# A change to a kernel

A Trainium2 kernel in Tile for eight cores. Each change is traced through the code before it is run; then its result is given, and at the end why.

## The inputs

From the reference program:

~~~python
kernel_name = 'mk_macaron_d1_jaxref_r8_f62fdc'
~~~

The reference program's inputs, by name, type and shape, before any split over the cores:

~~~text
L0_attn_hidden_states: bfloat16 [8, 512, 128]
L0_attn_W_in: bfloat16 [128, 256]
L0_attn_W_xproj: bfloat16 [128, 40]
L0_attn_W_dt: bfloat16 [8, 128]
L0_attn_b_dt: bfloat16 [128]
L0_attn_A_log: bfloat16 [128, 16]
L0_attn_D: bfloat16 [128]
L0_attn_W_out: bfloat16 [256, 128]
L0_attn_K_x: bfloat16 [128, 1, 4]
L0_attn_b_x: bfloat16 [128]
L0_attn_K_z: bfloat16 [128, 1, 4]
L0_attn_b_z: bfloat16 [128]
L0_ffn_router_w: bfloat16 [16, 128]
L0_ffn_bias: bfloat16 [16]
L0_ffn_gate_w: bfloat16 [16, 128, 128]
L0_ffn_up_w: bfloat16 [16, 128, 128]
L0_ffn_down_w: bfloat16 [16, 128, 128]
L0_ffn_sh_gate_w: bfloat16 [128, 256]
L0_ffn_sh_up_w: bfloat16 [128, 256]
L0_ffn_sh_down_w: bfloat16 [256, 128]
~~~

## The kernel

This version passes the check below. Parts that the changes do not touch are left out, as marked.

~~~python
import numpy as np
from concourse import mybir, bass
from concourse.kernels.custom_comms.mesh import tile_mesh_allgather_device
F32 = mybir.dt.float32
F16 = mybir.dt.float16
BF16 = mybir.dt.bfloat16
I32 = mybir.dt.int32
ACT = mybir.ActivationFunctionType
ALU = mybir.AluOpType
AX = mybir.AxisListType
G8 = [list(range(8))]
P, L, H, NE, GN, W = 128, 512, 256, 16, 4, 258
def input_shard_spec():
    return {"L0_attn_hidden_states": (("core_a", "core_b", "hbm"), None, None)}
def kernel(tc, ins, outs):
# ... lines 16 to 22 left out
    V, Q, E = nc.vector, nc.gpsimd, mybir.EngineType
    with tc.sbuf_pool(name="w", bufs=1) as wp, tc.sbuf_pool(name="s", bufs=1) as sp, tc.sbuf_pool(
        name="r", bufs=2
    ) as rp, tc.psum_pool(name="ps", bufs=1) as pp:
        xin = wp.tile([P, 2, 2, P], BF16, name="xin")
# ... lines 28 to 30 left out
        id32 = wp.tile([P, P], F32, name="id32")
        idd = nc.inline_tensor(np.eye(P, dtype=np.float32), name="idd")
        nc.sync.dma_start(out=id32[:], in_=idd[:, :])
        rw = wp.tile([NE, P], BF16, name="rw")
        nc.scalar.dma_start(out=rw[:], in_=Fi("router_w")[:, :])
        alog = wp.tile([P, 16], BF16, name="alog")
        nc.gpsimd.dma_start(out=alog[:], in_=A("A_log")[:, :])
        biasb = wp.tile([P, NE], BF16, name="biasb")
        nc.gpsimd.dma_start(out=biasb[:], in_=Fi("bias")[:].partition_broadcast(P))
# ... lines 40 to 43 left out
        ltm = wp.tile([P, 4, 4], F32, name="ltm")
        nc.gpsimd.dma_start(out=ltm[:].rearrange("p a b -> p (a b)"), in_=ltd[:, :])
        gw = wp.tile([P, NE + 2, P], BF16, name="gw")
        uw = wp.tile([P, NE + 2, P], BF16, name="uw")
        dw = wp.tile([P, NE + 2, P], BF16, name="dw")
        nc.sync.dma_start(out=gw[:, 0:2], in_=Fi("sh_gate_w")[:, :].rearrange("d (s f) -> d s f", s=2))
        nc.sync.dma_start(out=uw[:, 0:2], in_=Fi("sh_up_w")[:, :].rearrange("d (s f) -> d s f", s=2))
        win = wp.tile([P, 256], BF16, name="win")
        for a in range(0, NE, 4):
            if a == 8:
                nc.sync.dma_start(out=win[:], in_=A("W_in")[:, :])
            nc.sync.dma_start(out=gw[:, a + 2 : a + 6], in_=Fi("gate_w")[a : a + 4].rearrange("e d f -> d e f"))
            nc.sync.dma_start(out=uw[:, a + 2 : a + 6], in_=Fi("up_w")[a : a + 4].rearrange("e d f -> d e f"))
        shd = wp.tile([P, 2, P], BF16, name="shd")
        nc.sync.dma_start(out=shd[:], in_=Fi("sh_down_w")[:, :].rearrange("(s f) d -> f s d", s=2))
        for a in range(0, NE, 8):
            nc.sync.dma_start(out=dw[:, a + 2 : a + 10], in_=Fi("down_w")[a : a + 8].rearrange("e d f -> d e f"))
        kb = wp.tile([P, 2, L], BF16, name="kb")
        nc.gpsimd.dma_start(out=kb[:, 0], in_=A("K_x")[:, :, :].rearrange("c o k -> (c o k)").partition_broadcast(P))
        nc.gpsimd.dma_start(out=kb[:, 1], in_=A("K_z")[:, :, :].rearrange("c o k -> (c o k)").partition_broadcast(P))
        wxp = wp.tile([P, 40], BF16, name="wxp")
        nc.sync.dma_start(out=wxp[:], in_=A("W_xproj")[:, :])
        wdt = wp.tile([8, P], BF16, name="wdt")
        nc.sync.dma_start(out=wdt[:], in_=A("W_dt")[:, :])
        wout = wp.tile([P, 2, P], BF16, name="wout")
        nc.sync.dma_start(out=wout[:], in_=A("W_out")[:, :].rearrange("(s c) d -> c s d", s=2))
        xex = wp.tile([2, P], BF16, name="xex")
        nc.sync.dma_start(out=xex[:], in_=A("hidden_states")[0, H : H + 2])
        vecs = wp.tile([P, 4], BF16, name="vecs")
        for i, k in enumerate(["b_x", "b_z", "b_dt", "D"]):
            nc.gpsimd.dma_start(out=vecs[:, i : i + 1], in_=A(k)[:].unsqueeze(1))
        with tc.manual_schedule(engines={E.PE, E.Activation, E.DVE, E.Pool}):
# ... lines 76 to 84 stand in the diff
            V.memset(mv1[:], 1.0)
            wts = [wp.tile([P, n, NE + 1], F32, name=f"wt{i}") for i, n in enumerate((4, 2, 2))]
            for w_ in wts:
                V.memset(w_[:, :, NE : NE + 1], 1e-20)
            idb = wp.tile([P, P], BF16, name="idb")
            rwT = wp.tile([P, NE], F32, name="rwT")
            biasp = wp.tile([P, NE], F32, name="biasp")
            id16 = wp.tile([P, P], F16, name="id16")
            aneg = wp.tile([P, 16], F32, name="aneg")
            pad = sp.tile([P, L + 4], F16, name="pad")
            Q.memset(pad[:], 0.0)
            db = [sp.tile([P, NE, W], F16, name=f"db{c}") for c in range(2)]
            dA = [sp.tile([P, NE, W], F16, name=f"dA{c}") for c in range(2)]
# ... lines 98 to 103 stand in the diff
                        fillers.pop(0)()
            def flush(fillers):
                while fillers:
# ... lines 107 to 127 stand in the diff
            def norm(dst, x, mv, rs):
                V.tensor_scalar(dst, x, mv[:, 0:1], rs, op0=ALU.subtract, op1=ALU.mult)
            def xpose(xn):
                pt = pp.tile([P, H], F32, tag="u", bufs=2, name="pt")
                for j in range(2):
                    nc.tensor.transpose(pt[:, j * P : (j + 1) * P], xn[j], id32[:])
                return pt
            def logits(x32, nt):
                lg = pp.tile([P, nt, NE], F32, tag="misc", bufs=2, name="lg")
                for j in range(nt):
                    nc.tensor.matmul(
                        lg[:, j], lhsT=x32[:, j * P : (j + 1) * P], rhs=rwT[:], start=(j == 0), stop=True,
                        skip_group_check=True,
                    )
                th = sp.tile([P, nt, NE], F32, tag=f"th{nt}", bufs=2, name="th")
                act(th[:], lg[:], ACT.Tanh, scale=0.5)
                return th
            def router(th, nt, c, wi):
                T = lambda shape, nm, dt=F32: sp.tile(shape, dt, tag=f"{nm}{nt}", bufs=2, name=nm)
                s = T([P, nt, NE], "s")
                V.scalar_tensor_tensor(
                    s[:], th[:], 0.5, biasp[:].unsqueeze(1).to_broadcast([P, nt, NE]), op0=ALU.mult, op1=ALU.add
                )
                sc = T([P, nt, NE], "sc")
                V.tensor_scalar(sc[:], th[:], 0.5, 0.5, op0=ALU.mult, op1=ALU.add)
                yield
                s4 = s[:].rearrange("p j (g a b) -> p (j g) a b", a=2, b=2)
# ... lines 155 to 157 left out
                V.tensor_tensor(sm[:], s4[:, :, :, 0], s4[:, :, :, 1], op=ALU.add)
                t1 = T([P, nt * 4], "t1")
                t2 = T([P, nt * 4], "t2")
                V.tensor_tensor(t1[:], mx[:, :, 0], mx[:, :, 1], op=ALU.add)
                V.tensor_tensor(t2[:], sm[:, :, 0], sm[:, :, 1], op=ALU.max)
                yield
                gs = T([P, nt, 4], "gs")
                V.tensor_tensor(gs[:].rearrange("p j g -> p (j g)"), t1[:], t2[:], op=ALU.max)
                yield
                cc = T([P, nt, 4, 2, 4], "cc")
                gj = gs[:].unsqueeze(2).to_broadcast([P, nt, 4, 4])
                gi = gs[:].unsqueeze(3).to_broadcast([P, nt, 4, 4])
                V.tensor_tensor(cc[:, :, :, 1], gj, gi, op=ALU.is_equal)
                V.tensor_tensor(cc[:, :, :, 0], gj, gi, op=ALU.is_gt)
                V.tensor_mul(cc[:, :, :, 1], cc[:, :, :, 1], ltm[:].unsqueeze(1).to_broadcast([P, nt, 4, 4]))
                yield
                rank = T([P, nt * 4], "rank")
                V.tensor_reduce(rank[:], cc[:].rearrange("p j g a h -> p (j g) (a h)"), axis=AX.X, op=ALU.add)
                yield
                ms = T([P, nt, NE], "ms")
                m4 = ms[:].rearrange("p j (g e) -> p (j g) e", e=4)
                V.scalar_tensor_tensor(
                    m4, rank[:].unsqueeze(2).to_broadcast([P, nt * 4, 4]), 1.5,
                    s[:].rearrange("p j (g e) -> p (j g) e", e=4), op0=ALU.is_lt, op1=ALU.mult,
                )
                em1 = T([P, nt * 4], "em1")
                V.tensor_scalar(em1[:], rank[:], 1.5, -1.0, op0=ALU.is_ge, op1=ALU.mult)
                yield
                V.tensor_add(m4, m4, em1[:].unsqueeze(2).to_broadcast([P, nt * 4, 4]))
                yield
# ... lines 188 to 191 left out
                yield
# ... lines 193 to 195 left out
                yield
                wt = wts[wi]
                V.scalar_tensor_tensor(wt[:, 0:nt, 0:NE], mr[:], -1.0e38, sc[:], op0=ALU.is_equal, op1=ALU.mult)
                yield
                den = T([P, nt], "den")
                V.tensor_reduce(den[:], wt[:, 0:nt], axis=AX.X, op=ALU.add)
                yield
                V.reciprocal(den[:], den[:])
                yield
                V.scalar_tensor_tensor(
                    c[:], wt[:, 0:nt, 0:NE], 1.25, den[:].unsqueeze(2).to_broadcast([P, nt, NE]), op0=ALU.mult, op1=ALU.mult
                )
            def c_rows(c, nt):
                ctp = pp.tile([NE, nt * P], F16, tag="misc", bufs=2, name="ctp")
                for j in range(nt):
                    nc.tensor.transpose(ctp[:, j * P : (j + 1) * P], c[:, j], id16[:])
                return ctp
            class Half:
                def __init__(self, xT, off, cb, c=None, j0=0, acc=None):
                    self.xT, self.off, self.cb, self.c, self.j0 = xT, off, cb, c, j0
                    self.h, self.u, self.g, self.a, self.p, self.acc = {}, {}, {}, {}, {}, acc
                def hu(self, q, part=3):
                    if part & 1:
                        self.h[q] = pp.tile([P, 2, H], F32, tag="h", bufs=2, name="hp")
                    if part & 2:
                        self.u[q] = pp.tile([P, 2, H], F32, tag="u", bufs=2, name="up")
                    for t, w in [(self.h[q], gw)] * (part & 1) + ([(self.u[q], uw)] if part & 2 else []):
                        for i in range(2):
                            nc.tensor.matmul(
                                t[:, i], lhsT=w[:, 2 * q + i], rhs=self.xT[:, self.off : self.off + H],
                                start=(i == 0), stop=True, skip_group_check=True,
                            )
                def sil(self, q):
                    self.g[q] = rp.tile([P, 2, H], F16, tag="g", bufs=10, name="g")
                    act(self.g[q][:], self.h[q][:], ACT.Silu)
                def ev(self, q):
                    t = rp.tile([P, 2, H], F16, tag="u16", bufs=9, name="u16")
                    nc.scalar.copy(t[:], self.u[q][:])
                    self.u[q] = t
                def pr(self, q, eng=None):
                    self.a[q] = rp.tile([P, 2, H], F16, tag="a", bufs=16, name="a")
                    (eng or V).tensor_mul(self.a[q][:], self.g[q][:], self.u[q][:])
                def cpe(self, q):
                    self.p[q] = pp.tile([P, 2, H], F32, tag="misc", bufs=2, name="cpe")
                    for i in range(2):
                        for j in range(2):
                            e = 2 * q - 2 + i
                            nc.tensor.matmul(
                                self.p[q][:, i, j * P : (j + 1) * P],
                                lhsT=self.c[:, self.j0 + j, e : e + 1].to_broadcast([P, P]), rhs=id16[:],
                                start=(i + j == 0), stop=True, skip_group_check=True,
                            )
                def cm(self, q, eng=None):
                    a2 = rp.tile([P, 2, H], F16, tag="a2", bufs=16, name="a2")
                    cv = self.p[q][:] if q in self.p else self.cb[:, 2 * q - 2 : 2 * q]
                    (eng or V).tensor_mul(a2[:], self.a[q][:], cv)
                    self.a[q] = a2
                def base(self, ident, res):
                    for j in range(2):
                        nc.tensor.matmul(
                            self.acc[:, j], lhsT=ident, rhs=res[:, j], start=(j == 0), stop=False,
                            skip_group_check=True,
                        )
                def dn(self, q):
                    for i in range(2):
                        for j in range(2):
                            nc.tensor.matmul(
# ... lines 263 to 268 stand in the diff
            rs0 = sp.tile([P, 4], F32, name="rs0")
            xn0 = sp.tile([P, 4, P], F32, name="xn0")
            for j in range(4):
                V.bn_stats(st0[:, j], xs[j])
            for j in range(4):
                V.bn_aggr(mv0[:, j], st0[:, j])
            V.tensor_copy(idb[:], id32[:])
            act(rs0[:], mv0[:, :, 1], ACT.Ln, bias=eps[:])
            act(rs0[:], rs0[:], ACT.Exp, scale=-0.5)
            act(aneg[:], alog[:], ACT.Exp)
            load("silu_and_others")
# ... lines 280 to 288 stand in the diff
                pt = xpose([xn0[:, 2 * h], xn0[:, 2 * h + 1]])
                V.tensor_copy(x32[:, h * H : (h + 1) * H], pt[:])
                nc.scalar.copy(xT[:, h * H : (h + 1) * H], pt[:])
            V.tensor_scalar(biasp[:], biasb[:], 0.5, None, op0=ALU.add)
            cb = sp.tile([P, 2, NE, H], F16, tag="cb", name="cb")
            c1 = sp.tile([P, 4, NE], F16, name="c1")
            accA = pp.tile([P, 3, P], F32, tag="acc0", name="accA")
            accB = pp.tile([P, 2, P], F32, tag="acc1", name="accB")
            FA = Half(xT, 0, cb[:, 0], c1, 0, accA)
            FB = Half(xT, H, cb[:, 1], c1, 2, accB)
            th = logits(x32, 4)
# ... lines 300 to 306 stand in the diff
            for _ in router(th, 4, c1, 0):
# ... lines 308 to 421 stand in the diff
            du = sp.tile([P, L], F16, name="du")
            st1 = sp.tile([P, 3, 6], F32, name="st1")
            for j in range(2):
                V.bn_stats(st1[:, j], accA[:, j])
            V.bn_stats(st1[0:2, 2], accA[0:2, 2])
            for j in range(2):
                V.bn_aggr(mv1[:, j], st1[:, j])
            V.bn_aggr(mv1[0:2, 2], st1[0:2, 2])
            rs1 = sp.tile([P, 3], F32, name="rs1")
# ... lines 431 to 456 stand in the diff
                    nc.tensor.matmul(
                        cp[:], lhsT=wk[:, h, k], rhs=pad[:, t0 + k : t0 + k + n], start=(k == 0), stop=(k == 3)
                    )
                return cp
            cu0 = conv(0, 0, H)
# ... lines 462 to 477 stand in the diff
                    V.tensor_copy(bc[:], bcp[:])
                else:
                    nc.scalar.copy(bc[:], bcp[:])
                bd = tc.dram_tile([32, H], F16, name=f"bd{c}")
                nc.sync.dma_start(out=bd[:, :], in_=bc[:])
                for n in range((16, 0)[c], (20, 4)[c]):
                    nc.sync.dma_start(out=bcb[c][:, n], in_=bc[n : n + 1, :].unsqueeze(1).to_broadcast([1, P, H]))
                for o in ((16,) if c else ()) + (4, 20, 8, 24, 12, 28):
                    nc.sync.dma_start(out=bcb[c][:, o : o + 4], in_=bd[o : o + 4, :].partition_broadcast(P))
            def proj(c):
                cs = slice(c * H, (c + 1) * H)
                vp = pp.tile([P, H], F32, tag="h", bufs=2, name="vp")
                nc.tensor.matmul(vp[:], lhsT=mdt[:], rhs=u[:, cs], start=True, stop=True)
                if c == 0:
                    bcp = pp.tile([32, H], F32, tag="u", bufs=2, name="bcp")
                    nc.tensor.matmul(bcp[:], lhsT=wxp[:, 8:40], rhs=u[:, cs], start=True, stop=True)
                    bc_out(0, bcp)
                act(dl[:, cs], vp[:], ACT.Softplus, bias=vec[:, 2:3])
                load(LNE)
            def oterm(c, src, w):
                for j in range(2):
                    nc.tensor.matmul(
# ... lines 500 to 515 stand in the diff
                bp = pp.tile([P, 2, H], F32, tag="misc", bufs=2, name="bp")
                for i in range(2):
                    nc.tensor.matmul(
                        bp[:, i], lhsT=wxp[:, 8 + n + i : 9 + n + i].to_broadcast([P, P]), rhs=u[:, 0:H],
# ... lines 520 to 531 stand in the diff
            rs2 = sp.tile([P, 2], F32, name="rs2")
            def bs(c):
                return slice(c * H, (c + 1) * H)
            def mkdu(c):
                V.tensor_mul(du[:, bs(c)], dl[:, bs(c)], u[:, bs(c)])
            def dbu(c, g):
                n0 = g * GN
                if c == 0 and g == 0:
                    for n in range(0, 4, 2):
                        V.tensor_mul(
                            db[c][:, n : n + 2, 2:], bb0[n // 2][:], du[:, bs(c)].unsqueeze(1).to_broadcast([P, 2, H])
                        )
                    return
                k = 4 if g == 0 else 2
                V.tensor_mul(
                    db[c][:, n0 : n0 + k, 2:], bcb[c][:, n0 : n0 + k],
                    du[:, bs(c)].unsqueeze(1).to_broadcast([P, k, H]),
                )
            def dbq(c, g):
                n0 = g * GN + 2
                Q.tensor_mul(
                    db[c][:, n0 : n0 + 2, 2:], bcb[c][:, n0 : n0 + 2],
                    du[:, bs(c)].unsqueeze(1).to_broadcast([P, 2, H]),
# ... lines 555 to 578 stand in the diff
                            stop=(g == 3 and n == 3), skip_group_check=True,
                        )
            mkdu(0)
            dbu(0, 0)
            dbq(0, 1)
            for j in range(2):
                V.bn_stats(st2[:, j], accB[:, j])
            for j in range(2):
                V.bn_aggr(mv2[:, j], st2[:, j])
            exps(0, 0, 6)
# ... lines 589 to 599 stand in the diff
                nc.tensor.transpose(ptm2[:, j], xn2[:, j], id16[:])
            dbu(0, 1)
            hcm(0, 0)
            V.tensor_copy(pad[:, 3 + H : 1 + L].rearrange("p (t j) -> p j t", j=2), ptm2[:, 0:2, 1:P])
            dbq(0, 2)
            cu1 = conv(0, H, H)
            load("gelu_and_others")
            act(u[:, H:L], cu1[:], ACT.Gelu, bias=vec[:, 0:1])
            cz = conv(1, 0, L)
            act(z[:], cz[:], ACT.Gelu, bias=vec[:, 1:2])
            bcp = pp.tile([32, H], F32, tag="u", bufs=2, name="bcp")
            nc.tensor.matmul(bcp[:], lhsT=wxp[:, 8:40], rhs=u[:, H:L], start=True, stop=True)
            bc_out(1, bcp)
            load("softplus")
            scan(0, 1)
            dbu(0, 2)
            hcm(0, 1)
# ... lines 617 to 625 stand in the diff
            hcm(0, 2)
            op(0, 2)
            oterm(0, z, wout[:, 1])
            oterm(1, u, dwo[:])
            oterm(1, z, wout[:, 1])
            mkdu(1)
            scan(0, 3)
            exps(1, 0, 10)
            dbq(1, 1)
# ... lines 635 to 641 stand in the diff
            c2 = [sp.tile([P, 2, NE], F16, name=f"c2{c}") for c in range(2)]
            st3 = sp.tile([P, 2, 2, 6], F32, name="st3")
# ... lines 644 to 651 stand in the diff
                for j in range(2):
                    V.bn_aggr(mv3[:, c, j], st3[:, c, j])
# ... lines 654 to 660 stand in the diff
            def ga(q, ev=True):
                GA.hu(q)
                GA.sil(q)
                if ev:
                    GA.ev(q)
            def gb(q, ev=True):
                GB.hu(q)
                GB.sil(q)
                if ev:
                    GB.ev(q)
            dbu(1, 1)
            stats3(0)
            scan(1, 0)
            act(rs3[0][:], mv3[:, 0, :, 1], ACT.Ln, bias=eps[:])
            act(rs3[0][:], rs3[0][:], ACT.Exp, scale=-0.5)
            exps(1, 10, NE)
            load("silu_and_others")
            norm3(0)
            ptA = xpose([xn3[:, 0, 0], xn3[:, 0, 1]])
            nc.scalar.copy(xT2[:, 0:H], ptA[:])
            nc.scalar.copy(x322[:, 0:H], ptA[:])
            GA.hu(0, 1)
            GA.sil(0)
            thA = logits(x322[:, 0:H], 2)
            GA.hu(0, 2)
# ... lines 686 to 692 stand in the diff
            dbu(1, 2)
            hcm(1, 1)
            dbq(1, 3)
            ga(2)
            op(1, 1)
            ga(3)
            scan(1, 2)
            ra = router(thA, 2, c2[0], 1)
            steps(ra, 2)
            dbu(1, 3)
            steps(ra, 1)
            hcm(1, 2)
            steps(ra, 2)
            GA.pr(0, Q)
            ga(4)
            op(1, 2)
# ... lines 709 to 754 stand in the diff
                GA.cm(q, Q)
# ... lines 756 to 813 stand in the diff
                stream=c,
            )
            nc.sync.dma_start(
                out=out[:, c * H : (c + 1) * H, :].rearrange("r (p j) d -> p r (j d)", p=P), in_=every[c][:]
            )
~~~

## The check

Each version is built for the chip and then run in the instruction-level simulator with its race detector on. The run must end, and the outputs must be finite and agree with the reference within bounds. A version can fail by a data race, a semaphore race, a deadlock, NaN or inf, wrong values, a read of memory that it has not written, or a refusal by the build. The simulator fills memory that was never written with NaN and refuses most reads of bytes that still belong to an earlier tile. Tile gives a tile its slot at its first write; tiles of one tag take their slots in the order in which the code first writes them, while other ready work may be reordered; a deadlock over slots is found when the kernel is built.

## Change 1, to the kernel above

~~~diff
--- before.py
+++ after.py
@@ -76,9 +76,6 @@
             load(LNE)
             wz = wp.tile([P, L], F16, name="wz")
             V.memset(wz[:], 1.0)
-            for _ in range(6):
-                jp = pp.tile([P, L], F32, tag="h", bufs=2, name="jp")
-                nc.tensor.matmul(jp[:], lhsT=wz[:, 0:P], rhs=wz[:], start=True, stop=True)
             eps = wp.tile([P, 1], F32, name="eps")
             V.memset(eps[:], 1e-5)
             mv1 = wp.tile([P, 3, 2], F32, name="mv1")
@@ -98,6 +95,7 @@
             for c in range(2):
                 Q.memset(db[c][:, :, 0:2], 0.0)
                 Q.memset(dA[c][:, :, 0:2], 0.0)
+            nop = lambda: None
             def weave(gen, fillers, every=1):
                 for i, _ in enumerate(gen):
                     if fillers and i % every == 0:
@@ -107,21 +105,29 @@
                     fillers.pop(0)()
             def newton(mv, n, rs):
                 v = rp.tile([P, n], F32, tag="nv", name="nv")
+                v2 = rp.tile([P, n], F32, tag="nv2", name="nv2")
                 t = rp.tile([P, n], F32, tag="nt", name="nt")
+                k = 0.703952253
                 V.tensor_scalar(v[:], mv, 1e-5, None, op0=ALU.add)
-                V.tensor_scalar(t[:].bitcast(I32), v[:].bitcast(I32), 1, None, op0=ALU.logical_shift_right)
                 yield
                 V.tensor_scalar(
-                    rs[:].bitcast(I32), t[:].bitcast(I32), -1.0, float(0x5F1FFFF9), op0=ALU.mult, op1=ALU.add
-                )
-                yield
-                for k, m in ((0.703952253, 0.703952253 * 2.38924456), (0.5, 1.5)):
-                    V.tensor_mul(t[:], rs[:], rs[:])
+                    rs[:].bitcast(I32), v[:].bitcast(I32), -0.5, float(0x5F1FFFF9), op0=ALU.mult, op1=ALU.add
+                )
+                V.tensor_scalar(v2[:], v[:], 0.5 * k**3, None, op0=ALU.mult)
+                yield
+                for vv, m in ((v, 2.38924456), (v2, 1.5 * k)):
+                    for j in range(n):
+                        V.scalar_tensor_tensor(
+                            t[:, j : j + 1], rs[:, j : j + 1], vv[:, j : j + 1], rs[:, j : j + 1], op0=ALU.mult,
+                            op1=ALU.mult,
+                        )
                     yield
-                    V.scalar_tensor_tensor(t[:], t[:], -k, v[:], op0=ALU.mult, op1=ALU.mult)
+                    V.scalar_tensor_tensor(rs[:], t[:], m, rs[:], op0=ALU.subtract, op1=ALU.mult)
                     yield
-                    V.scalar_tensor_tensor(rs[:], t[:], m, rs[:], op0=ALU.add, op1=ALU.mult)
-                    yield
+            def warm(n):
+                for _ in range(n):
+                    jp = pp.tile([P, L], F32, tag="h", bufs=2, name="jp")
+                    nc.tensor.matmul(jp[:], lhsT=wz[:, 0:P], rhs=wz[:], start=True, stop=True)
             def stats(x, st, mv):
                 V.bn_stats(st, x)
                 V.bn_aggr(mv, st)
@@ -263,6 +269,7 @@
                                 self.acc[:, j], lhsT=self.a[q][:, i, j * P : (j + 1) * P], rhs=dw[:, 2 * q + i],
                                 start=False, stop=(q == 8 and i == 1), skip_group_check=True,
                             )
+            warm(8)
             xs = [xin[:, h, j] for h in range(2) for j in range(2)]
             st0 = sp.tile([P, 4, 6], F32, name="st0")
             mv0 = sp.tile([P, 4, 2], F32, name="mv0")
@@ -280,9 +287,9 @@
             ps0 = pp.tile([P, NE], BF16, tag="misc", bufs=2, name="ps0")
             nc.tensor.transpose(ps0[:], rw[:], idb[:NE, :NE])
             V.tensor_copy(id16[:], id32[:])
-            V.tensor_copy(rwT[:], ps0[:])
             for j in range(4):
                 norm(xn0[:, j], xs[j], mv0[:, j], rs0[:, j : j + 1])
+            V.tensor_copy(rwT[:], ps0[:])
             xT = sp.tile([P, L], F16, tag="xT", bufs=2, name="xT")
             x32 = sp.tile([P, L], F32, name="x32")
             for h in range(2):
@@ -300,7 +307,28 @@
             FA.hu(0)
             FA.sil(0)
             FA.ev(0)
-            for q in range(1, 6):
+            FA.hu(1)
+            FA.sil(1)
+            FA.ev(1)
+            hx = pp.tile([P, 2, NE + 2, 2], F32, tag="misc", bufs=2, name="hx")
+            for i, w in enumerate((gw, uw)):
+                for q in range(NE + 2):
+                    nc.tensor.matmul(
+                        hx[:, i, q], lhsT=w[:, q], rhs=xT[:, H:L:P], start=(i + q == 0), stop=True,
+                        skip_group_check=True,
+                    )
+            FA.hu(2)
+            FA.sil(2)
+            FA.ev(2)
+            gx = sp.tile([P, NE + 2, 2], F16, name="gx")
+            ux = sp.tile([P, NE + 2, 2], F16, name="ux")
+            ax = sp.tile([P, NE + 2, 2], F16, name="ax")
+            FA.hu(3)
+            FA.sil(3)
+            act(gx[:], hx[:, 0], ACT.Silu)
+            nc.scalar.copy(ux[:], hx[:, 1])
+            FA.ev(3)
+            for q in range(4, 6):
                 FA.hu(q)
                 FA.sil(q)
                 FA.ev(q)
@@ -308,114 +336,100 @@
                 pass
             Q.tensor_scalar_mul(aneg[:], aneg[:], -1.0)
             wk = wp.tile([P, 2, 4, P], F16, name="wk")
-            for h in range(2):
+            def mkwk(h):
                 for k in range(4):
                     Q.tensor_mul(
                         wk[:, h, k, :], win[:, h * P : (h + 1) * P],
                         kb[:, h].rearrange("p (c k) -> p k c", k=4)[:, k, :],
                     )
-            Q.tensor_scalar_mul(dw[:, 0:2], shd[:], 0.5)
             vec = wp.tile([P, 4], F32, name="vec")
             dwo = wp.tile([P, P], F16, name="dwo")
             wxT = wp.tile([8, P], BF16, name="wxT")
             mdt = wp.tile([P, P], F16, name="mdt")
+            mkwk(0)
+            for q in range(3):
+                FA.pr(q, Q)
+            Q.tensor_scalar_mul(dw[:, 0:2], shd[:], 0.5)
+            FA.pr(3, Q)
+            Q.tensor_copy(vec[:], vecs[:])
             def fb(q):
                 FB.hu(q)
                 FB.sil(q)
-                if q < 7:
+                if q < 6:
                     FB.ev(q)
             cT = sp.tile([NE, L], F16, name="cT")
             ctp = c_rows(c1, 4)
             FA.cpe(1)
-            FA.pr(0)
-            FA.pr(1)
             V.tensor_copy(cT[:], ctp[:])
             for e in range(6, NE):
-                (nc.sync, nc.gpsimd)[e % 2].dma_start(
+                nc.sync.dma_start(
                     out=cb[:, 0, e], in_=cT[e : e + 1, 0:H].unsqueeze(1).to_broadcast([1, P, H])
                 )
-            cd = tc.dram_tile([NE, H], F16, name="cd1")
-            nc.sync.dma_start(out=cd[:, :], in_=cT[:, H:])
-            for e in range(0, NE, 4):
-                nc.sync.dma_start(out=cb[:, 1, e : e + 4], in_=cd[e : e + 4, :].partition_broadcast(P))
+            for e in range(NE):
+                nc.sync.dma_start(
+                    out=cb[:, 1, e], in_=cT[e : e + 1, H:L].unsqueeze(1).to_broadcast([1, P, H])
+                )
+            FA.cpe(2)
             FA.hu(6)
             FA.sil(6)
             FA.ev(6)
-            FA.pr(2)
             FA.cm(1)
-            FA.cpe(2)
+            FA.cpe(3)
             FA.hu(7)
             FA.sil(7)
-            FA.pr(3)
+            V.tensor_mul(ax[:], gx[:], ux[:])
             FA.cm(2)
-            hx = pp.tile([P, 2, NE + 2, 2], F32, tag="misc", bufs=2, name="hx")
-            for i, w in enumerate((gw, uw)):
-                for q in range(NE + 2):
-                    nc.tensor.matmul(
-                        hx[:, i, q], lhsT=w[:, q], rhs=xT[:, H:L:P], start=(i + q == 0), stop=True,
-                        skip_group_check=True,
-                    )
-            FA.pr(7)
-            FA.hu(8)
-            FA.sil(8)
-            gx = sp.tile([P, NE + 2, 2], F16, name="gx")
-            ux = sp.tile([P, NE + 2, 2], F16, name="ux")
-            ax = sp.tile([P, NE + 2, 2], F16, name="ax")
-            act(gx[:], hx[:, 0], ACT.Silu)
-            nc.scalar.copy(ux[:], hx[:, 1])
-            FA.cpe(3)
-            fb(0)
+            cxb = pp.tile([P, 2, NE], F32, tag="misc", bufs=2, name="cxb")
+            for j in range(2):
+                nc.tensor.matmul(
+                    cxb[:, j], lhsT=id16[:, 0:1].to_broadcast([P, P]), rhs=c1[:, 2 + j], start=(j == 0), stop=True,
+                    skip_group_check=True,
+                )
             FA.base(idb[:], xin[:, 0])
             nc.tensor.matmul(
                 accA[0:2, 2], lhsT=idb[0:2, 0:2], rhs=xex[:], start=False, stop=False, skip_group_check=True
             )
             FA.dn(0)
+            FA.hu(8)
+            FA.sil(8)
+            FA.cm(3)
+            FA.pr(7)
+            V.tensor_mul(ax[:, 2:], ax[:, 2:], cxb[:].rearrange("p j e -> p e j"))
+            FA.pr(8)
             FA.dn(1)
-            FA.pr(8)
-            FA.cm(3)
-            cxb = pp.tile([P, 2, NE], F32, tag="misc", bufs=2, name="cxb")
-            for j in range(2):
-                nc.tensor.matmul(
-                    cxb[:, j], lhsT=id16[:, 0:1].to_broadcast([P, P]), rhs=c1[:, 2 + j], start=(j == 0), stop=True,
-                    skip_group_check=True,
-                )
-            FA.pr(4)
-            V.tensor_mul(ax[:], gx[:], ux[:])
             FA.dn(2)
-            fb(1)
             FA.dn(3)
-            FA.pr(5)
-            V.tensor_mul(ax[:, 2:], ax[:, 2:], cxb[:].rearrange("p j e -> p e j"))
-            FA.cm(4)
-            FA.pr(6)
-            FA.cm(5)
-            fb(2)
-            FA.dn(4)
+            fb(0)
             for e in range(NE + 2):
                 nc.tensor.matmul(
                     accA[0:2, 2], lhsT=ax[:, e], rhs=dw[:, e], start=False, stop=(e == NE + 1),
                     skip_group_check=True,
                 )
+            fb(1)
+            FA.pr(4)
+            FA.pr(5)
+            FA.cm(4)
+            FA.pr(6)
+            FA.cm(5)
             FA.cm(7)
             FA.cm(6)
             FA.cm(8)
+            FA.dn(4)
             FA.dn(5)
+            fb(2)
+            FA.dn(7)
+            FA.dn(6)
+            FA.dn(8)
             fb(3)
-            FA.dn(6)
-            FA.dn(7)
-            FA.dn(8)
-            fb(4)
-            for q in range(2):
-                FB.pr(q, Q)
-            Q.tensor_copy(vec[:], vecs[:])
+            FB.pr(0, Q)
+            FB.pr(1, Q)
             Q.tensor_scalar_mul(dwo[:], wout[:, 0, :], vec[:, 3:4])
-            for q in range(2, 5):
-                FB.pr(q, Q)
+            FB.pr(2, Q)
+            FB.pr(3, Q)
             ps1 = pp.tile([8, P], BF16, tag="misc", bufs=2, name="ps1")
             nc.tensor.transpose(ps1[:], wxp[:, 0:8], idb[:])
             ps2 = pp.tile([P, P], F32, tag="misc", bufs=2, name="ps2")
-            fb(5)
-            x1 = sp.tile([P, 2, 2, P], F32, name="x1")
+            fb(4)
             u = sp.tile([P, L], F16, name="u")
             z = sp.tile([P, L], F16, name="z")
             dl = sp.tile([P, L], F32, name="dl")
@@ -431,26 +445,28 @@
             def w1():
                 V.tensor_copy(wxT[:], ps1[:])
                 nc.tensor.matmul(ps2[:], lhsT=wxT[:], rhs=wdt[:], start=True, stop=True)
-            fl = [w1, lambda: None, lambda: None, lambda: None, lambda: V.tensor_copy(mdt[:], ps2[:])]
+            fl = [w1, nop, lambda: FB.cm(1), nop, lambda: V.tensor_copy(mdt[:], ps2[:])]
             weave(newton(mv1[:, :, 1], 3, rs1), fl)
-            fb(6)
+            fb(5)
+            FB.pr(4, Q)
             FB.pr(5, Q)
-            FB.pr(6, Q)
+            mkwk(1)
             FB.base(idb[:], xin[:, 1])
             FB.dn(0)
+            fb(6)
             fb(7)
-            fb(8)
             xn1 = sp.tile([P, 3, P], F16, tag="xn1", bufs=2, name="xn1")
             for j in range(2):
                 norm(xn1[:, j], accA[:, j], mv1[:, j], rs1[:, j : j + 1])
             norm(xn1[0:2, 2], accA[0:2, 2], mv1[0:2, 2], rs1[0:2, 2:3])
+            FB.pr(6)
             ptm = pp.tile([P, 3, P], F16, tag="misc", bufs=2, name="ptm")
             for j in range(2):
                 nc.tensor.transpose(ptm[:, j], xn1[:, j], id16[:])
             nc.tensor.transpose(ptm[:, 2, 0:2], xn1[0:2, 2], id16[0:2, 0:2])
+            fb(8)
             V.tensor_copy(pad[:, 1 : 1 + H].rearrange("p (t j) -> p j t", j=2), ptm[:, 0:2])
             V.tensor_copy(pad[:, 1 + H : 3 + H], ptm[:, 2, 0:2])
-            FB.pr(7)
             def conv(h, t0, n):
                 cp = pp.tile([P, n], F32, tag="h", bufs=2, name="cp")
                 for k in range(4):
@@ -462,16 +478,14 @@
             load("gelu_and_others")
             act(u[:, 0:H], cu0[:], ACT.Gelu, bias=vec[:, 0:1])
             load("softplus")
+            FB.pr(7)
+            FB.pr(8)
             for q in range(1, 4):
                 FB.cm(q)
-                if q < 3:
-                    FB.dn(q)
-            FB.pr(8)
-            for q in range(4, 6):
-                FB.cm(q)
+                FB.dn(q)
+            FB.cm(4)
             bcb = [sp.tile([P, 32, H], F16, name=f"bcb{c}") for c in range(2)]
-            opsA = pp.tile([P, 2, P], F32, tag="acc0", name="opsA")
-            ops = [opsA, None]
+            ops = [accA, accB]
             def bc_out(c, bcp):
                 bc = rp.tile([32, H], F16, tag="bc", name="bc")
                 if c == 0:
@@ -500,16 +514,9 @@
                         ops[c][:, j], lhsT=src[:, c * H + j : (c + 1) * H : 2], rhs=w, start=False,
                         stop=False, skip_group_check=True,
                     )
-            def obase(c):
-                for j in range(2):
-                    nc.tensor.matmul(
-                        ops[c][:, j], lhsT=id32[:], rhs=x1[:, c, j], start=(j == 0), stop=False,
-                        skip_group_check=True,
-                    )
             def exps(c, lo, hi):
                 for n in range(lo, hi):
                     act(dA[c][:, n, 2:], dl[:, c * H : (c + 1) * H], ACT.Exp, scale=aneg[:, n : n + 1])
-            V.tensor_copy(x1[:, 0], accA[:, 0:2])
             proj(0)
             bb0 = []
             for n in range(0, 4, 2):
@@ -520,12 +527,10 @@
                         start=(i == 0), stop=True, skip_group_check=True,
                     )
                 bb0.append(bp)
-            for q in range(3, 6):
-                FB.dn(q)
-            for q in range(6, 9):
+            FB.dn(4)
+            for q in range(5, 9):
                 FB.cm(q)
                 FB.dn(q)
-            obase(0)
             oterm(0, u, dwo[:])
             st2 = sp.tile([P, 2, 6], F32, name="st2")
             mv2 = sp.tile([P, 2, 2], F32, name="mv2")
@@ -555,24 +560,27 @@
                 )
             hh, hc = {}, {}
             fl_ = lambda t: t.rearrange("p n l -> p (n l)")
-            def scan(c, g):
+            def scan(c, g, lo=0, hi=GN):
                 n0 = g * GN
-                hh[c, g] = rp.tile([P, GN, W], F16, tag="hh", name="hh")
+                if lo == 0:
+                    hh[c, g] = rp.tile([P, GN, W], F16, tag="hh", name="hh")
                 V.tensor_tensor_scan(
-                    fl_(hh[c, g][:]), fl_(dA[c][:, n0 : n0 + GN]), fl_(db[c][:, n0 : n0 + GN]), 0.0,
+                    fl_(hh[c, g][:, lo:hi]), fl_(dA[c][:, n0 + lo : n0 + hi]), fl_(db[c][:, n0 + lo : n0 + hi]), 0.0,
                     op0=ALU.mult, op1=ALU.add,
                 )
-                if c == 0:
+                if c == 0 and hi == GN:
                     Q.tensor_copy(db[1][:, n0 : n0 + GN, 1:2], hh[c, g][:, :, W - 1 : W])
-            def hcm(c, g):
+            def hcm(c, g, lo=0, hi=2, pool=2):
                 n0 = g * GN
-                hc[c, g] = rp.tile([P, GN, H], F16, tag="hc", name="hc")
-                k = 4 if g == 3 else 2
-                V.tensor_mul(hc[c, g][:, 0:k], hh[c, g][:, 0:k, 2:], bcb[c][:, 16 + n0 : 16 + n0 + k])
-                if k < 4:
-                    Q.tensor_mul(hc[c, g][:, k:4], hh[c, g][:, k:4, 2:], bcb[c][:, 16 + n0 + k : 20 + n0])
-            def op(c, g):
-                for n in range(GN):
+                if lo == 0:
+                    hc[c, g] = rp.tile([P, GN, H], F16, tag="hc", name="hc")
+                V.tensor_mul(
+                    hc[c, g][:, lo:hi], hh[c, g][:, lo:hi, 2:], bcb[c][:, 16 + n0 + lo : 16 + n0 + hi]
+                )
+                if pool:
+                    Q.tensor_mul(hc[c, g][:, hi:4], hh[c, g][:, hi:4, 2:], bcb[c][:, 16 + n0 + hi : 20 + n0])
+            def op(c, g, lo=0, hi=GN):
+                for n in range(lo, hi):
                     for j in range(2):
                         nc.tensor.matmul(
                             ops[c][:, j], lhsT=hc[c, g][:, n, j::2], rhs=wout[:, 0], start=False,
@@ -589,11 +597,11 @@
             act(rs2[:], mv2[:, :, 1], ACT.Ln, bias=eps[:])
             act(rs2[:], rs2[:], ACT.Exp, scale=-0.5)
             exps(0, 6, 12)
-            scan(0, 0)
+            scan(0, 0, 0, 2)
+            scan(0, 0, 2, 4)
             xn2 = sp.tile([P, 3, P], F16, tag="xn1", bufs=2, name="xn2")
             for j in range(2):
                 norm(xn2[:, j], accB[:, j], mv2[:, j], rs2[:, j : j + 1])
-            nc.scalar.copy(x1[:, 1], accB[:])
             exps(0, 12, NE)
             ptm2 = pp.tile([P, 2, P], F16, tag="misc", bufs=2, name="ptm2")
             for j in range(2):
@@ -617,9 +625,6 @@
             dbq(0, 3)
             proj(1)
             op(0, 0)
-            opsB = pp.tile([P, 2, P], F32, tag="acc1", name="opsB")
-            ops[1] = opsB
-            obase(1)
             op(0, 1)
             scan(0, 2)
             dbu(0, 3)
@@ -635,7 +640,6 @@
             hcm(0, 3)
             op(0, 3)
             dbu(1, 0)
-            x2 = sp.tile([P, 2, 2, P], F32, name="x2")
             xT2 = sp.tile([P, L], F16, tag="xT", bufs=2, name="xT2")
             x322 = sp.tile([P, L], F32, tag="x322", name="x322")
             cb2 = sp.tile([P, NE, H], F16, tag="cb", name="cb2")
@@ -644,8 +648,9 @@
             mv3 = sp.tile([P, 2, 2, 2], F32, name="mv3")
             rs3 = [sp.tile([P, 2], F32, name=f"rs3{c}") for c in range(2)]
             xn3 = sp.tile([P, 2, 2, P], F32, name="xn3")
-            GA = Half(xT2, 0, cb2, c2[0], 0)
-            GB = Half(xT2, H, None, c2[1], 0)
+            cb3 = sp.tile([P, NE, H], F16, name="cb3")
+            GA = Half(xT2, 0, cb2, c2[0], 0, accA)
+            GB = Half(xT2, H, cb3, c2[1], 0, accB)
             def stats3(c):
                 for j in range(2):
                     V.bn_stats(st3[:, c, j], ops[c][:, j])
@@ -654,7 +659,6 @@
             def norm3(c):
                 for j in range(2):
                     norm(xn3[:, c, j], ops[c][:, j], mv3[:, c, j], rs3[c][:, j : j + 1])
-            nop = lambda: None
             def steps(gen, n):
                 for _ in range(n):
                     next(gen, None)
@@ -686,7 +690,6 @@
             GA.ev(0)
             hcm(1, 0)
             dbq(1, 2)
-            nc.scalar.copy(x2[:, 0], ops[0][:])
             ga(1)
             op(1, 0)
             scan(1, 1)
@@ -709,46 +712,43 @@
             ga(5)
             GA.pr(2, Q)
             ga(6)
-            scan(1, 3)
+            scan(1, 3, 0, 2)
             steps(ra, 1)
-            hcm(1, 3)
+            scan(1, 3, 2, 4)
+            hcm(1, 3, 0, 2, 0)
+            hcm(1, 3, 2, 4, 0)
             ga(7)
             op(1, 3)
             ga(8)
             steps(ra, 3)
             stats3(1)
             nb = newton(mv3[:, 1, :, 1], 2, rs3[1])
-            for i in range(9):
+            for i in range(6):
                 steps(nb, 1)
                 steps(ra, 1)
-                if i in (5, 7):
-                    GA.pr(i - 4)
+            norm3(1)
             steps(ra, 20)
+            warm(4)
             ctpA = c_rows(c2[0], 2)
             cTA = sp.tile([NE, H], F16, tag="cT2", name="cTA")
             nc.scalar.copy(cTA[:], ctpA[:])
-            norm3(1)
             GA.pr(4, Q)
             GA.pr(5, Q)
             GA.pr(6, Q)
+            warm(4)
             ptB = xpose([xn3[:, 1, 0], xn3[:, 1, 1]])
+            GA.pr(1)
             V.tensor_copy(x322[:, H:L], ptB[:])
             nc.scalar.copy(xT2[:, H:L], ptB[:])
-            cdA = tc.dram_tile([NE, H], F16, name="cd2")
-            nc.sync.dma_start(out=cdA[:, :], in_=cTA[:])
-            for e in range(4):
+            for e in range(NE):
                 nc.sync.dma_start(out=cb2[:, e], in_=cTA[e : e + 1, :].unsqueeze(1).to_broadcast([1, P, H]))
-            for e in range(4, NE, 4):
-                nc.sync.dma_start(out=cb2[:, e : e + 4], in_=cdA[e : e + 4, :].partition_broadcast(P))
             thB = logits(x322[:, H:L], 2)
             gb(0)
             gb(1)
-            accA2 = pp.tile([P, 2, P], F32, tag="acc0", name="accA2")
-            GA.acc = accA2
             gb(2)
-            nc.scalar.copy(x2[:, 1], ops[1][:])
             gb(3)
             gb(4)
+            GA.pr(3)
             GA.pr(7)
             GA.pr(8)
             for q in range(1, 9):
@@ -756,58 +756,54 @@
             fl = [nop, nop, lambda: GB.pr(0), nop, nop, lambda: GB.pr(1), nop, nop, lambda: GB.pr(2),
                   nop, nop, nop]
             weave(router(thB, 2, c2[1], 2), fl)
+            GA.dn(0)
+            GA.dn(1)
+            ctpB = c_rows(c2[1], 2)
             GB.cpe(1)
+            cTB = sp.tile([NE, H], F16, tag="cT2", name="cTB")
+            V.tensor_copy(cTB[:], ctpB[:])
+            for e in range(6, NE):
+                nc.sync.dma_start(out=cb3[:, e], in_=cTB[e : e + 1, :].unsqueeze(1).to_broadcast([1, P, H]))
+            gb(5)
             GB.cpe(2)
-            gb(5)
-            accB2 = pp.tile([P, 2, P], F32, tag="acc1", name="accB2")
-            GB.acc = accB2
-            GB.base(id32[:], x2[:, 1])
-            GB.dn(0)
             GB.pr(3)
             GB.cm(1)
             GB.cpe(3)
             gb(6)
+            GB.dn(0)
             GB.pr(4)
             GB.cm(2)
-            GB.cpe(4)
             GB.dn(1)
-            GA.base(id32[:], x2[:, 0])
-            GA.dn(0)
-            GA.dn(1)
-            gb(7, False)
-            GB.cm(3)
-            GB.cpe(5)
-            GB.dn(2)
             GA.dn(2)
             GB.pr(5)
+            GB.cm(3)
+            gb(7)
+            GB.dn(2)
+            GA.dn(3)
+            GA.dn(4)
+            GB.dn(3)
+            gb(8)
+            GB.pr(6)
             GB.cm(4)
-            gb(8, False)
-            GB.dn(3)
-            GB.cpe(6)
-            GA.dn(3)
-            GB.pr(6)
             GB.cm(5)
+            GB.cm(6)
+            GB.pr(7)
+            GB.cm(7)
             GB.dn(4)
-            GA.dn(4)
-            GB.cpe(7)
-            GB.pr(7)
-            GB.cm(6)
+            GA.dn(5)
             GB.dn(5)
-            GB.cpe(8)
-            GA.dn(5)
             GA.dn(6)
+            GB.dn(6)
             GA.dn(7)
             GA.dn(8)
+            GB.dn(7)
             GB.pr(8)
-            GB.cm(7)
-            GB.dn(6)
             mine = [sp.tile([P, 2, P], BF16, name=f"mine{c}") for c in range(2)]
             every = [sp.tile([P, 8, 2 * P], BF16, name=f"every{c}") for c in range(2)]
-            nc.scalar.copy(mine[0][:], accA2[:])
+            nc.scalar.copy(mine[0][:], accA[:, 0:2])
             GB.cm(8)
-            GB.dn(7)
             GB.dn(8)
-            nc.scalar.copy(mine[1][:], accB2[:])
+            nc.scalar.copy(mine[1][:], accB[:])
         for c in range(2):
             tile_mesh_allgather_device(
                 tc, every[c][:], mine[c][:].rearrange("p j d -> p (j d)"), "R p f -> S p R f", replica_groups=G8,
~~~

### Trace

1. Hunks in order.
 - Warm-up matmuls leave the head; `warm(n)` (tag "h") replaces them.
 - `newton` is rewritten with `v2`.
 - The `rwT` copy moves behind the norms.
 - `hx`, `gx` and `ux` move ahead of the router.
 - `mkwk`, the Pool products and the FA/FB order change; `fb` now evicts for `q < 6`.
 - The `cb` broadcasts come straight from `cT`.
 - `fl` gains `FB.cm(1)`.
 - `ops = [accA, accB]`; `x1`, `x2`, `obase`, `opsA` and `opsB` go.
 - `scan`, `hcm` and `op` take ranges.
 - `cb3` (8192 bytes) arrives, and GA/GB accumulate in `accA`/`accB`.
 - The tail is reordered.

2. Newton. Does the algebra still give one over the square root? The old first step is y1 = k·y·(m − v·y²). The new one is y' = (v·y² − m)·y = −y1/k. With `v2` = 0.5·k³·v, the second product is t = 0.5·k·v·y1². Then (t − 1.5k)·y' = y1·(1.5 − 0.5·v·y1²), which is right. The yields are 1 + 1 + 2·2 = 6, and the final `rs` is written before the sixth, so `for i in range(6)` with `steps(nb, 1)` completes it before `norm3(1)`. `-0.5` on the int32 view replaces shift and negate, within rounding.

3. Tag "misc", two slots, in PE order: ps0, lg, hx, ctp, cpe1, cpe2, cpe3, cxb, ps1, ps2, ptm. Can PE block for ever? hx takes ps0's slot, freed by the `rwT` copy. ctp takes lg's, freed by the tanh. cpe1 takes hx's, freed by ScalarE's `gx` and `ux`, which precede `FA.ev(3)`. cpe2 takes ctp's, freed by the `cT` copy, first on VectorE. cpe3 waits for `FA.cm(1)`, whose `a[1]` is made by Pool, and cxb for `FA.cm(2)`. None of these needs a later PE instruction.

4. Tag "u", two slots. FA's u7 and u8 stay in PSUM. FB's u0 takes u7's slot after VectorE's `FA.pr(7)`, and u1 takes u8's after `FA.pr(8)`; both are issued ahead of work that needs FB. With `if q < 6`, FB's u6, u7 and u8 stay in PSUM. `fb(8)` needs u6's slot, and `FB.pr(6)` on VectorE comes before the `pad` copies. It needs only sil(6), so PE goes on. `FB.pr(6)` has no `Q`, so Pool never touches PSUM, which the PSUM page of the Trainium skill forbids.

5. SBUF rings. u16 has 9 slots: FB.ev(2) reuses FA u16(0), freed by Pool's `FA.pr(0)`; FB.ev(5) reuses the one freed by `FA.pr(3)`. g has 10: FB g5 needs a fifth slot back, after those of `FA.pr(0)` to `FA.pr(3)`, and `FA.pr(7)`, on VectorE ahead of the weave, frees it. a has 16: the seventeenth, FB's a7, needs one of FA's slots back, and `FA.cm(1)` frees a1's. All close on earlier instructions.

6. Accumulators. Does accumulation onto `accA` after a finished group lose the residual? `base` starts with `start=(j == 0)`, clearing the bank's bits once; every later `dn`, `oterm` and `op` is `start=False`, and no other tile shares the bank. The PSUM page says the last flag has no observable effect, so the sum continues: x1, then x2, then the output, replacing the copies of `x1` and `x2`. The norm reads of `accA` are traced before `oterm(0, u, dwo[:])`, and those of `accB` before `oterm(1, ...)`. Same-bank accesses are tracked dependencies. This holds.

7. Broadcast coverage. `cb[:, 0, e]` is written for e = 6..15; FA q = 1..3 use `cpe`, q = 4 reads 6:8 and q = 8 reads 14:16. `cb[:, 1]` and `cb2` are written for all sixteen. `cb3` is written for 6..15, and GB q = 1..3 use `cpe`. No unwritten bytes are read.

8. FB routed scaling, run by hand. `FB.pr(1, Q)` sets `a[1]` = g·u. `weave(newton(...), fl)` pops one filler per yield with `every=1`: i = 0 `w1`, i = 1 `nop`, i = 2 `lambda: FB.cm(1)`. Newton gives six yields, so the third filler certainly runs. `cm` does `tensor_mul(a2, self.a[q], cv)` and then `self.a[q] = a2`, so `a[1]` is now g·u·c.
 Later stands
 `for q in range(1, 4):`
 `FB.cm(q)`
 `FB.dn(q)`.
 Its first trip is q = 1, so `FB.cm(1)` runs again on the replaced tile: `a[1]` = g·u·c². `FB.dn(1)` then feeds that to `accB`. Trips q = 2 and q = 3 multiply once each; `FB.cm(4)` and `range(5, 9)` also once.
 Could anything skip one call? `cm` holds no flag, and no other `FB.pr(1)` resets `a[1]`. Does `dn(1)` run before the loop? Only `FB.dn(0)` does. So experts 0 and 1 are weighted by the square of their gate for every token of the second half.

9. Size of the error. The gate is 1.25 times a score over the sum of the chosen scores, so it is a fraction when several are chosen, and zero otherwise. Squared, it shrinks the contribution of experts 0 and 1 to a part of its value, for tokens that choose them. `accB` feeds the norm, the state-space part, the second FFN and the residual, so the error reaches the outputs. It stays finite. The check's bounds are not printed.

10. Other order. GA `dn` follows `GA.cm(q, Q)` for each q. GB has cm(q) before dn(q) for q = 1..8, once each. `op(1, 3)` follows both `hcm(1, 3, ...)` parts, which cover 0:2 and 2:4. `scan` in two parts starts each from 0.0. Is state carried across n? Columns 0:2 of dA are zero, so each n is reset anyway; splitting changes nothing.

11. Space. `cb3` adds 8192 bytes, `nv2` about 64, and `x1`/`x2` free 4096: net about +4160. The printed tiles with 32-byte padding come to about 25.2 KB in "w", 127.8 KB in "s" (including assumed router scratch) and 61.7 KB in "r", near 214.7 KB, against a limit the SBUF page gives only as about 208 KiB (212,992 bytes). Some scratch tiles stand in left-out lines and the usable figure is approximate, so a refusal for space stays a possibility, not a finding.

12. Weighing. The double `FB.cm(1)` is certain on every schedule and gives finite wrong sums. A refusal by the allocator would come earlier but rests on unseen tiles. No race, cycle or unwritten read was found. The forecast is wrong values, with looseness of the bounds and the space total as the doubts.

Verdict before the run: it gives wrong values (chance of passing: 8 in 100).

### Result

The version was refused by the build.

~~~text
ValueError: Not enough space for pool "r" with 60.25 kb per partition, max_allocated=0 in MemoryType.SB. There was 58.375 kb per partition left
Pool allocated at kernel.py:29
~~~

## Trying a fix

Pool "r" wants 60.25 kb and 58.375 kb is left, so 1.875 kb is missing. The pool holds 51 slots of 1024 bytes (`g` 10, `u16` 9, `a` 16, `a2` 16), `hh` 4160, `hc` 4096, `bc` 1024 and Newton scratch 192: 61,696 bytes. The line that set it off is `cb3 = sp.tile([P, NE, H], F16, name="cb3")`, 8192 bytes against 4096 freed by `x1` and `x2`. Step 11 named this only as a possibility. A repair must free 1920 bytes. Tag "cb" is sized by `cb`, 16,384 bytes, and `cb2` fills half; the other half can hold `cb3` without shortening a ring. Step 8's doubled `FB.cm(1)` is a second fault, mended by dropping the loop's repeat.

~~~diff
--- before.py
+++ after.py
@@ -481,5 +481,6 @@
             FB.pr(7)
             FB.pr(8)
-            for q in range(1, 4):
+            FB.dn(1)
+            for q in range(2, 4):
                 FB.cm(q)
                 FB.dn(q)
@@ -643,5 +644,5 @@
             xT2 = sp.tile([P, L], F16, tag="xT", bufs=2, name="xT2")
             x322 = sp.tile([P, L], F32, tag="x322", name="x322")
-            cb2 = sp.tile([P, NE, H], F16, tag="cb", name="cb2")
+            cb2 = sp.tile([P, 2, NE, H], F16, tag="cb", name="cb2")
             c2 = [sp.tile([P, 2, NE], F16, name=f"c2{c}") for c in range(2)]
             st3 = sp.tile([P, 2, 2, 6], F32, name="st3")
@@ -649,7 +650,6 @@
             rs3 = [sp.tile([P, 2], F32, name=f"rs3{c}") for c in range(2)]
             xn3 = sp.tile([P, 2, 2, P], F32, name="xn3")
-            cb3 = sp.tile([P, NE, H], F16, name="cb3")
-            GA = Half(xT2, 0, cb2, c2[0], 0, accA)
-            GB = Half(xT2, H, cb3, c2[1], 0, accB)
+            GA = Half(xT2, 0, cb2[:, 0], c2[0], 0, accA)
+            GB = Half(xT2, H, cb2[:, 1], c2[1], 0, accB)
             def stats3(c):
                 for j in range(2):
@@ -742,5 +742,5 @@
             nc.scalar.copy(xT2[:, H:L], ptB[:])
             for e in range(NE):
-                nc.sync.dma_start(out=cb2[:, e], in_=cTA[e : e + 1, :].unsqueeze(1).to_broadcast([1, P, H]))
+                nc.sync.dma_start(out=cb2[:, 0, e], in_=cTA[e : e + 1, :].unsqueeze(1).to_broadcast([1, P, H]))
             thB = logits(x322[:, H:L], 2)
             gb(0)
@@ -764,5 +764,5 @@
             V.tensor_copy(cTB[:], ctpB[:])
             for e in range(6, NE):
-                nc.sync.dma_start(out=cb3[:, e], in_=cTB[e : e + 1, :].unsqueeze(1).to_broadcast([1, P, H]))
+                nc.sync.dma_start(out=cb2[:, 1, e], in_=cTB[e : e + 1, :].unsqueeze(1).to_broadcast([1, P, H]))
             gb(5)
             GB.cpe(2)
~~~

Dropping `cb3` leaves 66.375 kb for pool "r", which needs 60.25. The slot of tag "cb" keeps its size, and `cb2` still waits for the last FB product. GB reads rows 6 to 15 of the second half, all written. Experts 0 and 1 are now scaled once, before `FB.dn(1)`. The remaining risk is a fault the refused build hid, such as a slot cycle around `GA.pr(3)`, which frees slots for `gb(3)`; the engine orders show no cycle. Chance of passing: 82 in 100.

The patched version passed the check.

The run confirms that the pools now fit and that the rest of the patched version passes, which was not run on a chip. The patch cures the space fault and gives up nothing the change set out to do. No run tested the hunk that drops the second `FB.cm(1)` alone. The forecast's "frees slots for `gb(3)`" is off: the six products written ahead of `GA.pr(3)` already free the `u16` and `g` slots that `gb(0)` to `gb(4)` need.

## Why change 1 failed

The rule is that all SBUF pools share one space per partition, and that the slots of one tag are as large as its largest tile. The second part is a fact of Tile's allocator, and the limit itself comes from the message. Before the change the same pools fitted with 2240 bytes to spare; `cb3` less `x1` and `x2`, with the two padded slots of "nv2", adds 4160.

On a chip. The build refuses this version, so no program exists and nothing reaches a chip.

The trace in hindsight. Step 11 had the fault in hand and set it aside: "near 214.7 KB, against a limit" of about 208 KiB, then "a possibility, not a finding". It took the unseen tiles as a reason for doubt, although they can only add to the printed ones. The printed tiles sum to 25,216 in "w", about 126,000 in "s" and 61,696 in "r", about 213,000 in all. `mx` and `sm`, whose sizes their printed uses fix, add 768 and pass the limit that the SBUF page of the Trainium skill gives approximately. Step 12 then ranked wrong values above a refusal that comes first.

Step 8's double `FB.cm(1)` stands as a second fault on paper: the refused build never ran it, and the patched version, with `FB.dn(1)` and `range(2, 4)`, lacks it. Step 9 overstates: the gate is 1.25 times a share, so above a share of 0.8 it exceeds one and squaring enlarges it.

To carry over. When a change adds an SBUF tile to a nearly full kernel, add up all pools that are open at the same time, with padding and `bufs`, and treat a printed total above the usable size as a finding. Check also whether an existing tag's slot already has the room.
